# A change to a kernel

A Trainium2 kernel in Tile for eight cores. Each change is traced through the code before it is run; then its result is given, and at the end why.

## The inputs

From the reference program:

~~~python
kernel_name = 'mk_xattn_ffn_d1_seqx_r8_dc7007'
~~~

The reference program's inputs, by name, type and shape, before any split over the cores:

~~~text
x: bfloat16 [32, 64, 256]
ctx_2048: bfloat16 [32, 64, 256]
L0_xattn_Wq: bfloat16 [64, 64]
L0_xattn_bq: bfloat16 [64]
L0_xattn_Wk: bfloat16 [64, 64]
L0_xattn_bk: bfloat16 [64]
L0_xattn_Wv: bfloat16 [64, 64]
L0_xattn_bv: bfloat16 [64]
L0_xattn_Wo: bfloat16 [64, 64]
L0_xattn_bo: bfloat16 [64]
L0_ffn_w1: bfloat16 [704, 256]
L0_ffn_w2: bfloat16 [256, 704]
L0_ffn_w3: bfloat16 [704, 256]
~~~

## The kernel

This version passes the check below.

~~~python
import contextlib
import math
import ml_dtypes
import numpy as np
import concourse.bass as bass
import concourse.tile as tile
from concourse import mybir
from concourse.kernels.custom_comms.operand import DstId, remote_transfer
from concourse.libnrt import (
    TRN2_NUM_CORES_PER_NODE,
    PhysicalAddress,
    get_dma_mask_from_physical,
    logical_to_physical_core_id,
)
F32 = mybir.dt.float32
BF16 = mybir.dt.bfloat16
F16 = mybir.dt.float16
ALU = mybir.AluOpType
ACTF = mybir.ActivationFunctionType
AX = mybir.AxisListType
NH, KC, T, C = 8, 8, 256, 64
HID = 704
HS = HID // 8
EPS = 1e-5
def input_shard_spec():
    ax = ("core_a", "core_b", "hbm")
    return {
        "x": (ax, None, None),
        "ctx_2048": (ax, None, None),
        "L0_ffn_w1": (ax, None),
        "L0_ffn_w3": (ax, None),
        "L0_ffn_w2": (None, ax),
    }
def _consts():
    inv = 1.0 / (10000.0 ** (np.arange(0, KC, 2, dtype=np.float32) / KC))
    ang = np.arange(T, dtype=np.float32)[None, :] * inv[:, None]
    cos, sin = np.cos(ang), np.sin(ang)
    r = np.arange(128) % 32
    f = r % 4
    qt = np.where((r < 16)[:, None], cos[f], sin[f])
    kt = np.where(((r // 8) % 2 == 0)[:, None], cos[f], sin[f])
    tabs = np.concatenate([qt, kt], axis=1).astype(np.float16)
    sel = np.zeros((2, 64, 256), np.float32)
    for h in range(NH):
        for rr in range(32):
            col = h * 32 + rr
            j = rr % 8
            for which in range(2):
                plain = (rr < 16) if which == 0 else ((rr // 8) % 2 == 0)
                if plain:
                    sel[which, h * 8 + j, col] = 1.0
                elif j < 4:
                    sel[which, h * 8 + j + 4, col] = -1.0
                else:
                    sel[which, h * 8 + j - 4, col] = 1.0
    pack = np.zeros((128, 1024), np.uint16)
    pack[0:64, 0:256] = sel[0].astype(ml_dtypes.bfloat16).view(np.uint16)
    pack[64:128, 0:256] = sel[1].astype(ml_dtypes.bfloat16).view(np.uint16)
    pack[:, 256:768] = tabs.view(np.uint16)
    pack[:, 768:896] = np.eye(128, dtype=np.float32).astype(ml_dtypes.bfloat16).view(np.uint16)
    pack[:, 896:1024] = np.eye(128, dtype=np.float16).view(np.uint16)
    return pack.view(ml_dtypes.bfloat16)
def kernel(tc, ins, outs):
    nc = tc.nc
    out = outs[0]
    pack_d = nc.inline_tensor(_consts(), "const_pack")
    ET = mybir.EngineType
    with (
        tc.sbuf_pool(name="cst", bufs=1) as cst,
        tc.sbuf_pool(name="wk", bufs=2) as wk,
        tc.sbuf_pool(name="pp", bufs=4) as ppool,
        tc.psum_pool(name="ps", bufs=1) as ps,
        tc.psum_pool(name="pso", bufs=1) as pso,
        contextlib.ExitStack() as stack,
    ):
        class Slots:
            def __init__(s):
                s.cm = None
            def split(s, name, bufs):
                s.close()
                s.cm = tc.psum_pool(name=name, bufs=bufs)
                s.pool = s.cm.__enter__()
            def close(s):
                if s.cm is not None:
                    s.cm.__exit__(None, None, None)
                s.cm = None
            def tile(s, *a, **k):
                return s.pool.tile(*a, **k)
        pss = Slots()
        pss.split("pss0", 3)
        stack.callback(pss.close)
        xs = cst.tile([128, 2, T], BF16, name="xs")
        cs = cst.tile([128, 2, T], BF16, name="cs")
        pack = cst.tile([128, 1024], BF16, name="pack")
        wqk = cst.tile([128, 64], BF16, name="wqk")
        wvo = cst.tile([64, 2, 64], BF16, name="wvo")
        bqk = cst.tile([128, 1], BF16, name="bqk")
        bvo = cst.tile([128, 2], BF16, name="bvo")
        w13 = cst.tile([HS, 2, 256], BF16, name="w13")
        w2s = cst.tile([128, 2, HS], BF16, name="w2s")
        wm13 = cst.tile([128, 352], BF16, name="wm13")
        wm2 = cst.tile([HS, 256], BF16, name="wm2")
        w13all = cst.tile([128, 8, 352], BF16, name="w13all")
        w2all = cst.tile([HS, 8, 256], BF16, name="w2all")
        w2r = cst.tile([128, 2, 3, 256], BF16, name="w2r")
        wsum = cst.tile([128, 4], F32, name="wsum")
        wsums = cst.tile([128, 8, 4], F32, name="wsums")
        every = [cst.tile([128, 8, T], BF16, name=f"every{p}") for p in range(2)]
        mine = [cst.tile([128, T], BF16, name=f"mine{p}") for p in range(2)]
        cc_ctx = tc.collective(
            replica_groups=[list(range(8))],
            shared_outs=[wsums[:], w13all[:], w2all[:], every[0][:], every[1][:]],
            sems=7,
        )
        def col(n):
            return ins[f"L0_xattn_{n}"][:].rearrange("(a b) -> a b", b=1)
        sel = pack[:, 0:256]
        tabs = pack[:, 256:768].bitcast(F16).rearrange("q (a t) -> q a t", a=2)
        idb = pack[:, 768:896]
        idh = pack[:, 896:1024].bitcast(F16)
        mhalf = cst.tile([128, 1], F32, name="mhalf")
        ones = cst.tile([128, 128], F32, name="ones")
        scr = cst.tile([128, 1], F32, name="scr")
        wrm = cst.tile([128, 512], BF16, name="wrm")
        v9a = [cst.tile([128, 4, NH, 9], BF16, name=f"v9_{a}") for a in range(2)]
        v9 = [v9a[b % 2][:, (b // 2) * 2 : (b // 2) * 2 + 2] for b in range(4)]
        woT = cst.tile([128, 128], F16, name="woT")
        po5 = pso.tile([128, 512], F32, name="po5")
        poall = po5[:, 0:288].rearrange("q (a b h c) -> q a b h c", a=2, b=2, h=NH)
        wd = po5[:, 0:288]
        wqs = cst.tile([128, 256], F16, name="wqs")
        wks = cst.tile([128, 256], BF16, name="wks")
        wvT = cst.tile([128, 64], BF16, name="wvT")
        bias = cst.tile([128, 4], F32, name="bias")
        bo2 = cst.tile([128, 1], F32, name="bo2")
        wm = cst.tile([128, 3], F32, name="wm")
        wsc = cst.tile([128, 3], F32, name="wsc")
        xn = [cst.tile([128, T], F16, name=f"xn{p}") for p in range(2)]
        on = [cst.tile([128, 2, 128], F16, name=f"on{p}") for p in range(2)]
        rdall = cst.tile([128, 64], F32, name="rdall")
        flag = cst.tile([1, 1], mybir.dt.int32, name="flag")
        ksc = cst.tile([128, 4, 2, 2, T], F16, name="ksc")
        vsc = cst.tile([128, 4, 2, NH, 9], BF16, name="vsc")
        kcur = cst.tile([128, 2, 2, T], F16, name="kcur")
        vcur = cst.tile([128, 2, NH, 9], BF16, name="vcur")
        osc = cst.tile([128, 4, 16, 8], F16, name="osc")
        def loads():
            nc.sync.dma_start(out=xs[:], in_=ins["x"].rearrange("(p a) c t -> (a c) p t", a=2))
            nc.scalar.dma_start(out=pack[:, 0:768], in_=pack_d[:, 0:768])
            nc.sync.dma_start(out=wqk[0:64, :], in_=ins["L0_xattn_Wq"][:, :])
            nc.sync.dma_start(out=wqk[64:128, :], in_=ins["L0_xattn_Wk"][:, :])
            nc.sync.dma_start(out=bqk[0:64, :], in_=col("bq"))
            nc.sync.dma_start(out=cs[:], in_=ins["ctx_2048"].rearrange("(p a) c t -> (a c) p t", a=2))
            nc.sync.dma_start(out=pack[:, 768:1024], in_=pack_d[:, 768:1024])
            nc.sync.dma_start(out=w13[:, 0, :], in_=ins["L0_ffn_w1"][:, :])
            nc.sync.dma_start(out=w13[:, 1, :], in_=ins["L0_ffn_w3"][:, :])
            nc.sync.dma_start(out=w2s[:], in_=ins["L0_ffn_w2"].rearrange("(k q) h -> q k h", q=128))
            for q in range(0, 64, 16):
                nc.sync.dma_start(out=wvo[q : q + 16, 1, :], in_=ins["L0_xattn_Wo"][q : q + 16, :])
            nc.gpsimd.dma_start(out=bqk[64:128, :], in_=col("bk"))
            nc.gpsimd.dma_start(out=wvo[:, 0, :], in_=ins["L0_xattn_Wv"][:, :])
        def loads2():
            for i, n in enumerate(("bv", "bo")):
                for d in range(2):
                    nc.gpsimd.dma_start(out=bvo[d * 64 : d * 64 + 64, i : i + 1], in_=col(n))
        def fills():
            nc.vector.memset(wrm[:], 0.0)
            nc.vector.memset(mhalf[:], -0.5)
            nc.scalar.activation(out=scr[:], in_=mhalf[:], func=ACTF.Exp)
            nc.vector.memset(ones[:], 1.0)
            nc.vector.memset(wsum[:], 0.0)
            for a in range(2):
                nc.vector.memset(v9a[a][:], 1.0)
            nc.vector.memset(woT[:], 0.0)
            nc.gpsimd.memset(w2r[0:32, :, 2, :], 0.0)
        def ln_stats(src, nm):
            st = wk.tile([128, 6], F32, name="st" + nm)
            mv = wk.tile([128, 2], F32, name="mv" + nm)
            nc.vector.bn_stats(out=st[:], in_=src)
            nc.vector.bn_aggr(out=mv[:], in_=st[:])
            return mv
        def ln1_a(p):
            mv = ln_stats(xs[:, p, :], "1")
            ve = wk.tile([128, 1], F32, name="ve1")
            rs = wk.tile([128, 1], F32, name="rs1")
            nc.vector.tensor_scalar(out=ve[:], in0=mv[:, 1:2], scalar1=EPS, scalar2=None, op0=ALU.add)
            nc.gpsimd.tensor_tensor(out=rs[:], in0=ve[:], in1=mhalf[:], op=ALU.pow)
            return mv, rs
        def ln1_b(p, mv, rs, eng):
            eng.tensor_scalar(out=xn[p][:], in0=xs[:, p, :], scalar1=mv[:, 0:1], scalar2=rs[:], op0=ALU.subtract, op1=ALU.mult)
        def warm(n, dst=None):
            for _ in range(n):
                nc.tensor.matmul(wd if dst is None else dst, lhsT=wrm[:, 0:128], rhs=wrm[:, 0 : 288 if dst is None else dst.shape[1]], start=True, stop=True)
        def prep_w(which, pq):
            w = slice(which * 64, which * 64 + 64)
            for d in range(2):
                nc.tensor.matmul(pq[d * 64 : d * 64 + 64, 0, 0:256], lhsT=wqk[w, :], rhs=sel[w, :], start=True, stop=True)
            nc.scalar.activation(out=(wks if which else wqs)[:], in_=pq[:, 0, 0:256], func=ACTF.Copy)
        def prep_b_mm(which, pq):
            w = slice(which * 64, which * 64 + 64)
            for j in range(2):
                nc.tensor.matmul(pq[:, 1, j : 1 + j], lhsT=sel[w, j * 128 : j * 128 + 128], rhs=bqk[w, :], start=True, stop=True)
        def prep_b(which, pq):
            nc.vector.tensor_copy(out=bias[:, which * 2 : which * 2 + 2], in_=pq[:, 1, 0:2])
        def prep_v():
            pwv = ps.tile([128, 64], F32, name="pwv", tag="m")
            for d in range(2):
                nc.tensor.matmul(pwv[d * 64 : d * 64 + 64, :], lhsT=wvo[:, 0, :], rhs=idb[0:64, 0:64], start=True, stop=True)
            nc.scalar.activation(out=wvT[:], in_=pwv[:], func=ACTF.Copy)
        strips = [[[cst.tile([128, 2, T], F16, name=f"st{p}{w}{j}") for j in range(2)] for w in range(2)] for p in range(2)]
        def rope_mm(dst, b, which, j):
            p, a = b // 2, b % 2
            s = slice(a * 64, a * 64 + 64)
            src = cs[s, p, :] if which else xn[p][s, :]
            nc.tensor.matmul(dst, lhsT=(wks if which else wqs)[s, j * 128 : j * 128 + 128], rhs=src, start=True, stop=True)
        def rope_fin(src, b, which, j):
            nc.vector.scalar_tensor_tensor(
                out=strips[b // 2][which][j][:, b % 2], in0=src, scalar=bias[:, which * 2 + j : which * 2 + j + 1],
                in1=tabs[:, which, :], op0=ALU.add, op1=ALU.mult,
            )
        pj = {}
        def rope_m(b, j):
            pj[b, j] = ps.tile([128, 2, T], F32, name="pj", tag="m")
            for which in (1, 0):
                rope_mm(pj[b, j][:, which, :], b, which, j)
        def rope_f(b, j):
            for which in (1, 0):
                rope_fin(pj[b, j][:, which, :], b, which, j)
        def rope(b, j):
            rope_m(b, j)
            rope_f(b, j)
        def vproj(a, pv):
            s = slice(a * 64, a * 64 + 64)
            for p in range(2):
                for st in range(2):
                    nc.tensor.matmul(pv[:, p * 2 + st, :], lhsT=cs[s, p, st * 128 : st * 128 + 128], rhs=wvT[s, :], start=True, stop=True)
            nc.vector.tensor_copy(
                out=v9a[a][:, :, :, 0:8], in_=pv.rearrange("q k (h c) -> q k h c", c=8),
            )
        pS, pe = {}, {}
        groups = [list(range(u, u + 3)) for u in range(0, 30, 3)] + [[30, 31]]
        def scores(g):
            us = groups[g]
            pS[g] = pss.tile([128, 3, 2, T], F32, name="pS", tag="s")
            for st in range(2):
                for i, u in enumerate(us):
                    b, j, hl = u // 8, u // 4 % 2, u % 4
                    r = slice(hl * 32, hl * 32 + 32)
                    nc.tensor.matmul(
                        pS[g][:, i, st, :], lhsT=strips[b // 2][1][j][r, b % 2, st * 128 : st * 128 + 128],
                        rhs=strips[b // 2][0][j][r, b % 2, :], start=True, stop=True, tile_position=(hl * 32, 0),
                    )
        def expo(g):
            us = groups[g]
            n = len(us)
            t = ppool.tile([128, 3, 2, T], BF16, name="pe")
            for i, u in enumerate(us):
                pe[u] = t[:, i]
            nc.scalar.activation(
                out=t[:, 0:n].rearrange("q a b t -> q (a b t)"), in_=pS[g][:, 0:n].rearrange("q a b t -> q (a b t)"),
                func=ACTF.Exp, scale=1.0 / math.sqrt(KC),
            )
        def pv_mm(g, po=None):
            for i, u in enumerate(groups[g]):
                b, h = u // 8, u % 8
                for tt in range(2):
                    for st in range(2):
                        nc.tensor.matmul(
                            poall[:, b % 2, tt, h, :] if po is None else po[:, tt, i, :],
                            lhsT=pe[u][:, st, tt * 128 : tt * 128 + 128],
                            rhs=v9[b][:, st, h, :], start=st == 0, stop=st == 1,
                        )
        def recip(b, h0, po):
            rd = rdall[:, b * 16 : b * 16 + 16].rearrange("q (a h) -> q a h", a=2)[:, :, h0 : h0 + po.shape[2]]
            nc.vector.reciprocal(out=rd, in_=po[:, :, :, 8])
        def scale_o(b, h0, po):
            p, a, n = b // 2, b % 2, po.shape[2]
            rd = rdall[:, b * 16 : b * 16 + 16].rearrange("q (a h) -> q a h", a=2)[:, :, h0 : h0 + n]
            nc.vector.tensor_tensor(
                out=on[p][:, :, a * 64 + h0 * 8 : a * 64 + (h0 + n) * 8].rearrange("q t (h c) -> q t h c", c=8),
                in0=po[:, :, :, 0:8], in1=rd.unsqueeze(3).broadcast_to([128, 2, n, 8]), op=ALU.mult,
            )
        def normalise(b, fill=()):
            fill = iter(fill)
            p, a = b // 2, b % 2
            po = poall[:, a]
            rd = rdall[:, b * 16 : b * 16 + 16]
            nc.vector.reciprocal(out=rd, in_=po.rearrange("q a h c -> q (a h) c")[:, :, 8])
            for tt in range(2):
                next(fill, lambda: None)()
                nc.vector.tensor_tensor(
                    out=on[p][:, tt, a * 64 : a * 64 + 64].rearrange("q (h c) -> q h c", c=8),
                    in0=po[:, tt, :, 0:8],
                    in1=rd[:, tt * 8 : tt * 8 + 8].unsqueeze(2).broadcast_to([128, 8, 8]), op=ALU.mult,
                )
        def absmax(dst, src):
            nc.vector.tensor_reduce(out=dst, in_=src, axis=AX.X, op=ALU.max, apply_absolute_value=True)
        class Ffn:
            def __init__(f, p, aux):
                f.p, f.aux = p, aux
                def t(n, w, dt=F32, np_=128):
                    return cst.tile([np_, w], dt, name=f"{n}_{p}")
                f.oT = t("oT", T, F16)
                f.x1, f.xc, f.xq = t("x1", T), t("xc", T), t("xq", T, F16)
                f.sx, f.ss, f.ve, f.rs, f.am, f.ac, f.ra = (t(n, 1) for n in ("sx", "ss", "ve", "rs", "am", "ac", "ra"))
                f.c0, f.c1, f.rc, f.ec, f.t0, f.t1, f.rh, f.c2 = (t(n, 1) for n in ("c0", "c1", "rc", "ec", "t0", "t1", "rh", "c2"))
                f.sq = t("sq", T, BF16)
                f.xqT = cst.tile([128, 2, 128], BF16, name=f"xqT_{p}")
                f.g, f.mg = t("g", HID), t("mg", 2)
                f.th = [t(f"th{ch}", 352) for ch in range(2)]
                f.hq = t("hq", HID, F16)
                f.hqT = cst.tile([128, 6, 128], BF16, name=f"hqT_{p}")
                f.p13, f.pth = {}, {}
            def o_tr(f, pool, tag, pt=None):
                f.pt = pool.tile([128, 2, 128], F16, name="ptO", tag=tag)[:] if pt is None else pt
                for tt in range(2):
                    nc.tensor.transpose(f.pt[:, tt, :], on[f.p][:, tt, :], idh)
            def o_evac(f, act):
                src = f.pt.rearrange("q a b -> q (a b)")
                if act:
                    nc.scalar.activation(out=f.oT[:], in_=src, func=ACTF.Copy)
                else:
                    nc.vector.tensor_copy(out=f.oT[:], in_=src)
            def proj(f, pool, tag, px=None):
                f.px = pool.tile([128, T], F32, name="px", tag=tag)[:] if px is None else px
                nc.tensor.matmul(f.px, lhsT=woT[:], rhs=f.oT[:], start=True, stop=True)
            def norm_a(f, fill=()):
                fill = iter(fill)
                step = lambda: next(fill, lambda: None)()
                nc.vector.scalar_tensor_tensor(out=f.x1[:], in0=f.px, scalar=bo2[:], in1=xs[:, f.p, :], op0=ALU.add, op1=ALU.add, accum_out=f.sx[:])
                step()
                nc.vector.tensor_scalar(out=f.xc[:], in0=f.x1[:], scalar1=float(T), scalar2=f.sx[:], op0=ALU.mult, op1=ALU.subtract)
                step()
                absmax(f.am[:], f.xc[:])
                step()
            def quant(f):
                nc.vector.tensor_scalar(out=f.xq[:], in0=f.xc[:], scalar1=f.ra[:], scalar2=1536.0, op0=ALU.mult, op1=ALU.add)
            def norm_b0(f, eng=nc.vector):
                eng.tensor_scalar(
                    out=f.ac[:], in0=f.am[:], scalar1=1.0 / 127.0, scalar2=T * EPS * math.sqrt(EPS) / 127.0, op0=ALU.mult, op1=ALU.max
                )
            def norm_b1(f):
                nc.vector.reciprocal(out=f.ra[:], in_=f.ac[:])
            def norm_b(f):
                f.norm_b0()
                f.norm_b1()
                f.quant()
            def var(f):
                nc.scalar.activation(out=f.sq[:], in_=f.xc[:], func=ACTF.Square, accum_out=f.ss[:])
            def norm_c(f):
                g = nc.gpsimd
                g.tensor_scalar(out=f.ve[:], in0=f.ss[:], scalar1=1.0 / T, scalar2=EPS * T * T, op0=ALU.mult, op1=ALU.add)
                g.tensor_tensor(out=f.rs[:], in0=f.ve[:], in1=mhalf[:], op=ALU.pow)
                g.tensor_scalar(out=f.c0[:], in0=f.ac[:], scalar1=f.rs[:], scalar2=wm[:, 0:1], op0=ALU.mult, op1=ALU.mult)
            def norm_d(f):
                g = nc.gpsimd
                g.tensor_scalar(out=f.c1[:], in0=f.ac[:], scalar1=f.rs[:], scalar2=wm[:, 1:2], op0=ALU.mult, op1=ALU.mult)
                g.tensor_scalar(out=f.rc[:], in0=f.ve[:], scalar1=f.rs[:], scalar2=f.ra[:], op0=ALU.mult, op1=ALU.mult)
            def norm_e(f):
                g = nc.gpsimd
                g.tensor_scalar(out=f.ec[:], in0=f.rc[:], scalar1=wsc[:, 1:2], scalar2=EPS / 127.0, op0=ALU.mult, op1=ALU.mult)
            def x_tr(f, pool, tag, ptx=None):
                f.ptx = pool.tile([128, 2, 128], F16, name="ptx", tag=tag)[:] if ptx is None else ptx
                for dk in range(2):
                    nc.tensor.transpose(f.ptx[:, dk, :], f.xq[:, dk * 128 : dk * 128 + 128], idh)
            def x_evac(f, act=False):
                if act:
                    nc.scalar.activation(out=f.xqT[:], in_=f.ptx, func=ACTF.Copy, bias=-1536.0)
                    return
                nc.vector.tensor_scalar(out=f.xqT[:], in0=f.ptx, scalar1=-1536.0, scalar2=None, op0=ALU.add)
            def mm1(f, ch, which, own=None):
                if ch not in f.p13:
                    if own is None:
                        two = pss.tile([128, 2, 512], F32, name=f"p13_{ch}", tag="s")
                        f.p13[ch] = [two[:, 0], two[:, 1]]
                    else:
                        f.p13[ch] = [own.tile([128, 512], F32, name="p13t", tag="m" if own is ps else "s")[:], None]
                if f.p13[ch][which] is None:
                    f.p13[ch][which] = pss.tile([128, 512], F32, name="p13u", tag="s")[:]
                for dk in range(2):
                    o = which * 176 + dk * 88
                    nc.tensor.matmul(
                        f.p13[ch][which][:, 0:352], lhsT=f.xqT[:, dk, :], rhs=w13all[:, ch * 4 : ch * 4 + 4, o : o + 88],
                        start=dk == 0, stop=dk == 1,
                    )
            def silu(f, ch):
                nc.scalar.activation(out=f.th[ch][:], in_=f.p13[ch][0][:, 0:352], func=ACTF.Silu, scale=f.c0[:])
            def gate(f, ch):
                nc.vector.tensor_tensor(out=f.g[:, ch * 352 : ch * 352 + 352], in0=f.th[ch][:], in1=f.p13[ch][1][:, 0:352], op=ALU.mult)
            def gmax(f, ch):
                absmax(f.mg[:, ch : ch + 1], f.g[:, ch * 352 : ch * 352 + 352])
            def gmax_all(f):
                absmax(f.mg[:, 0:1], f.g[:])
            def scale_all(f):
                nc.vector.tensor_scalar(out=f.t1[:], in0=f.mg[:, 0:1], scalar1=1.0 / 127.0, scalar2=f.ec[:], op0=ALU.mult, op1=ALU.max)
            def scale_a(f, eng=nc.vector):
                eng.tensor_scalar(out=f.t0[:], in0=f.mg[:, 0:1], scalar1=1.0 / 127.0, scalar2=f.ec[:], op0=ALU.mult, op1=ALU.max)
            def scale_b(f, eng=nc.vector):
                eng.tensor_scalar(out=f.t1[:], in0=f.mg[:, 1:2], scalar1=1.0 / 127.0, scalar2=f.t0[:], op0=ALU.mult, op1=ALU.max)
            def scale_c(f):
                nc.vector.reciprocal(out=f.rh[:], in_=f.t1[:])
            def hquant(f, ch, act, eng=None):
                o = slice(ch * 352, ch * 352 + 352)
                if eng is not None:
                    eng.tensor_scalar(out=f.hq[:, o], in0=f.g[:, o], scalar1=f.rh[:], scalar2=1536.0, op0=ALU.mult, op1=ALU.add)
                    return
                if act:
                    nc.scalar.activation(out=f.hq[:, o], in_=f.g[:, o], func=ACTF.Copy, scale=f.rh[:], bias=1536.0)
                else:
                    nc.vector.tensor_scalar(out=f.hq[:, o], in0=f.g[:, o], scalar1=f.rh[:], scalar2=1536.0, op0=ALU.mult, op1=ALU.add)
            def c2s(f):
                nc.gpsimd.tensor_tensor(out=f.t0[:], in0=f.t1[:], in1=f.c1[:], op=ALU.mult)
                nc.gpsimd.tensor_tensor(out=f.c2[:], in0=f.t0[:], in1=wm[:, 2:3], op=ALU.mult)
            def h_tr(f, ch, pool, tag, dst=None):
                f.pth[ch] = pool.tile([128, 3, 128], F16, name="pth", tag=tag)[:] if dst is None else dst
                for k, o in enumerate((0, 128, 224)):
                    nc.tensor.transpose(f.pth[ch][:, k, :], f.hq[:, ch * 352 + o : ch * 352 + o + 128], idh)
            def h_tr_k(f, k, dst):
                o = k // 3 * 352 + (0, 128, 224)[k % 3]
                nc.tensor.transpose(dst, f.hq[:, o : o + 128], idh)
            def h_evac_k(f, k, src, act):
                dst = f.hqT[:, k : k + src.shape[1], :]
                if act:
                    nc.scalar.activation(out=dst, in_=src, func=ACTF.Copy, bias=-1536.0)
                else:
                    nc.vector.tensor_scalar(out=dst, in0=src, scalar1=-1536.0, scalar2=None, op0=ALU.add)
            def h_evac(f, ch, act):
                dst = f.hqT[:, ch * 3 : ch * 3 + 3, :]
                if act:
                    nc.scalar.activation(out=dst, in_=f.pth[ch], func=ACTF.Copy, bias=-1536.0)
                else:
                    nc.vector.tensor_scalar(out=dst, in0=f.pth[ch], scalar1=-1536.0, scalar2=None, op0=ALU.add)
            def mm2(f, ch, alt=False, keep=False):
                if ch == 0 and not keep:
                    f.py = pss.tile([128, T], F32, name="py", tag="s") if alt else ps.tile([128, T], F32, name="py", tag="m")
                for k in range(3):
                    nc.tensor.matmul(
                        f.py[:], lhsT=f.hqT[:, ch * 3 + k, :], rhs=w2r[:, ch, k, :], start=ch == 0 and k == 0, stop=ch == 1 and k == 2
                    )
            def out(f):
                nc.vector.scalar_tensor_tensor(out=mine[f.p][:], in0=f.py[:], scalar=f.c2[:], in1=f.x1[:], op0=ALU.mult, op1=ALU.add)
        def wsum_abs(i):
            junk = wk.tile([128, 256], BF16, name="junk")
            nc.scalar.activation(out=junk[0:HS, :], in_=w13[:, i, :], func=ACTF.Abs, accum_out=wsum[0:HS, i : i + 1])
        def wsum_local(cc):
            wsum_abs(1)
            nc.vector.tensor_reduce(out=wsum[:, 2:3], in_=w2s[:].rearrange("q a b -> q (a b)"), axis=AX.X, op=ALU.add, apply_absolute_value=True)
            inc = cc.remote_dma_broadcast_einops(wsums[:], wsum[:], remote_sem=cc.sems[0], repeat="R p f -> S p R f")
            cc.wait_inc(cc.sems[0], inc, acquire=[wsums[:]])
        def out_w():
            pw = po5[:, 320:384]
            for d in range(2):
                nc.tensor.matmul(pw[d * 64 : d * 64 + 64, :], lhsT=wvo[:, 1, :], rhs=idb[0:64, 0:64], start=True, stop=True)
            for d in range(2):
                s = slice(d * 64, d * 64 + 64)
                nc.vector.tensor_copy(out=woT[s, s], in_=pw[s, :])
        def out_b():
            pb = po5[:, 384:385]
            nc.tensor.matmul(pb, lhsT=woT[:], rhs=bvo[:, 0:1], start=True, stop=True)
            nc.vector.tensor_tensor(out=bo2[:], in0=pb, in1=bvo[:, 1:2], op=ALU.add)
        def wquant(cc):
            pw = po5[:, 288:320]
            nc.tensor.matmul(pw, lhsT=ones[:], rhs=wsums[:].rearrange("q r f -> q (r f)"), start=True, stop=True)
            wt = wk.tile([128, 3], F32, name="wt")
            nc.vector.tensor_reduce(out=wt[:], in_=pw.rearrange("q (r f) -> q f r", f=4)[:, 0:3, :], axis=AX.X, op=ALU.add)
            nc.vector.tensor_scalar(out=wm[:], in0=wt[:], scalar1=1.0 / (HID * 256), scalar2=EPS, op0=ALU.mult, op1=ALU.max)
            nc.vector.reciprocal(out=wsc[:], in_=wm[:])
            for i in range(2):
                nc.gpsimd.tensor_scalar(out=w13[:, i, :], in0=w13[:, i, :], scalar1=wsc[0:HS, i : i + 1], scalar2=192.0, op0=ALU.mult, op1=ALU.add)
            f2 = w2s[:].rearrange("q a b -> q (a b)")
            nc.gpsimd.tensor_scalar(out=f2, in0=f2, scalar1=wsc[:, 2:3], scalar2=192.0, op0=ALU.mult, op1=ALU.add)
            yield
            f13 = w13[:].rearrange("q a b -> q (a b)")
            nc.vector.tensor_scalar(out=f13, in0=f13, scalar1=193.0, scalar2=191.0, op0=ALU.min, op1=ALU.max)
            nc.vector.tensor_scalar(out=f2, in0=f2, scalar1=193.0, scalar2=191.0, op0=ALU.min, op1=ALU.max)
            yield
            pt = ps.tile([128, 352], BF16, name="ptw", tag="m")
            for i in range(2):
                for dk in range(2):
                    o = i * 176 + dk * 88
                    nc.tensor.transpose(pt[:, o : o + 88], w13[:, i, dk * 128 : dk * 128 + 128], idb[0:HS, 0:HS])
            nc.vector.tensor_scalar(out=wm13[:], in0=pt[:], scalar1=-192.0, scalar2=None, op0=ALU.add)
            inc = cc.remote_dma_broadcast_einops(w13all[:], wm13[:], remote_sem=cc.sems[1], repeat="R p f -> S p R f")
            cc.wait_inc(cc.sems[1], inc, acquire=[w13all[:]])
            yield
            pt = ps.tile([HS, 256], BF16, name="ptw2", tag="m")
            for dk in range(2):
                nc.tensor.transpose(pt[:, dk * 128 : dk * 128 + 128], w2s[:, dk, :], idb)
            yield
            nc.scalar.activation(out=wm2[:], in_=pt[:], func=ACTF.Copy, bias=-192.0)
            inc = cc.remote_dma_broadcast_einops(w2all[:], wm2[:], remote_sem=cc.sems[6], repeat="R p f -> S p R f")
            cc.wait_inc(cc.sems[6], inc, acquire=[w2all[:]])
            src = w2all[:].rearrange("q (ch j) d -> j q ch d", ch=2)
            for k, p, n, j, q in ((0, 0, 88, 0, 0), (0, 88, 40, 1, 0), (1, 0, 48, 1, 40), (1, 48, 80, 2, 0), (2, 32, 8, 2, 80), (2, 40, 88, 3, 0)):
                nc.sync.dma_start(out=w2r[p : p + n, :, k, :], in_=src[j, q : q + n])
            yield
        def guard():
            cl = wk.tile([128, 64], F32, name="cl")
            cnt = wk.tile([128, 1], F32, name="cnt")
            nc.gpsimd.tensor_scalar(out=cl[:], in0=rdall[:], scalar1=1e20, scalar2=1e-20, op0=ALU.min, op1=ALU.max)
            yield
            nc.vector.scalar_tensor_tensor(out=cl[:], in0=cl[:], scalar=1.0, in1=rdall[:], op0=ALU.mult, op1=ALU.is_equal, accum_out=cnt[:])
            yield
            nc.tensor.matmul(poall[0:1, 0, 0, 0, 0:1], lhsT=ones[:, 0:1], rhs=cnt[:], start=True, stop=True)
            yield
            nc.scalar.activation(out=flag[:], in_=poall[0:1, 0, 0, 0, 0:1], func=ACTF.Copy, scale=-1.0, bias=8192.0)
            yield
        def redo(f0, f1):
            sc = 1.0 / math.sqrt(KC)
            rsc = pss.tile([128, 2, 512], F32, name="rsc", tag="s")
            for b in range(4):
                for w in range(2):
                    for j in range(2):
                        nc.gpsimd.tensor_copy(out=ksc[:, b, w, j, :], in_=strips[b // 2][w][j][:, b % 2, :])
                nc.gpsimd.tensor_copy(out=vsc[:, b], in_=v9[b])
            with tc.For_i(0, 4, 1) as b:
                bs = bass.ds(b, 1)
                nc.vector.tensor_copy(out=kcur[:], in_=ksc[:, bs].squeeze(1))
                nc.vector.tensor_copy(out=vcur[:], in_=vsc[:, bs].squeeze(1))
                for h in range(NH):
                    j, r = h // 4, slice((h % 4) * 32, (h % 4) * 32 + 32)
                    for tt in range(2):
                        pS2 = rsc[:, 0, 0:T]
                        mx = wk.tile([128, 1], F32, name="mx")
                        nm = wk.tile([128, 1], F32, name="nm")
                        pr = wk.tile([128, T], BF16, name="pr")
                        prT = wk.tile([128, 2, 128], BF16, name="prT")
                        nc.tensor.matmul(
                            pS2, lhsT=kcur[r, 0, j, tt * 128 : tt * 128 + 128], rhs=kcur[r, 1, j, :],
                            start=True, stop=True, tile_position=((h % 4) * 32, 0),
                        )
                        nc.vector.tensor_reduce(out=mx[:], in_=pS2, axis=AX.X, op=ALU.max)
                        nc.vector.tensor_scalar(out=nm[:], in0=mx[:], scalar1=-sc, scalar2=None, op0=ALU.mult)
                        nc.scalar.activation(out=pr[:], in_=pS2, func=ACTF.Exp, scale=sc, bias=nm[:])
                        pt2 = rsc[:, 1, 0:128].bitcast(BF16).rearrange("q (a b) -> q a b", a=2)
                        for st in range(2):
                            nc.tensor.transpose(pt2[:, st, :], pr[:, st * 128 : st * 128 + 128], idb)
                        nc.vector.tensor_copy(out=prT[:], in_=pt2)
                        for st in range(2):
                            nc.tensor.matmul(poall[:, 0, tt, h, :], lhsT=prT[:, st, :], rhs=vcur[:, st, h, :], start=st == 0, stop=st == 1)
                rd = wk.tile([128, 16], F32, name="rd")
                nc.vector.reciprocal(out=rd[:], in_=poall[:, 0].rearrange("q a h c -> q (a h) c")[:, :, 8])
                nc.vector.tensor_tensor(
                    out=osc[:, bs].squeeze(1), in0=poall[:, 0].rearrange("q a h c -> q (a h) c")[:, :, 0:8],
                    in1=rd[:].unsqueeze(2).broadcast_to([128, 16, 8]), op=ALU.mult,
                )
            for b in range(4):
                for tt in range(2):
                    nc.vector.tensor_copy(
                        out=on[b // 2][:, tt, (b % 2) * 64 : (b % 2) * 64 + 64].rearrange("q (h c) -> q h c", c=8), in_=osc[:, b, tt * 8 : tt * 8 + 8, :]
                    )
            r0, r1 = rsc[:, 0], rsc[:, 1]
            tr = r0[:, 0:128].bitcast(F16).rearrange("q (a b) -> q a b", a=2)
            for f in (f0, f1):
                f.o_tr(None, None, tr)
                f.o_evac(False)
                f.proj(None, None, r1[:, 0:T])
                f.norm_a()
                f.norm_b()
                f.var()
                f.norm_c()
                f.norm_d()
                f.norm_e()
                f.x_tr(None, None, tr)
                f.x_evac()
                f.p13 = {ch: [r0, r1] for ch in range(2)}
                for ch in range(2):
                    f.mm1(ch, 0)
                    f.mm1(ch, 1)
                    f.silu(ch)
                    f.gate(ch)
                    f.gmax(ch)
                f.scale_a()
                f.scale_b()
                f.scale_c()
                f.c2s()
                for ch in range(2):
                    f.hquant(ch, False)
                for ch in range(2):
                    f.h_tr(ch, None, None, r0[:, 0:192].bitcast(F16).rearrange("q (a b) -> q a b", a=3))
                    f.h_evac(ch, False)
                f.mm2(0, keep=True)
                f.mm2(1)
                if f is f0:
                    f.out()
        def h_tiles(pool, tag):
            return [
                pool.tile([128, 1, 128], F16, name="pth0", tag=tag)[:],
                pss.tile([128, 2, 128], F16, name="pth1", tag="s")[:],
                po5[:, 0:64].bitcast(F16).unsqueeze(1),
                pss.tile([128, 2, 128], F16, name="pth4", tag="s")[:],
            ]
        def h_trs(f, pth):
            for k, i, j in ((0, 0, 0), (1, 1, 0), (2, 1, 1), (3, 2, 0), (4, 3, 0), (5, 3, 1)):
                f.h_tr_k(k, pth[i][:, j, :])
        def arms():
            for arm in tc.SwitchCoreId([ET.Pool], n=4 * TRN2_NUM_CORES_PER_NODE):
                yield arm, arm.logical % 8
        def gather(cc, p):
            dst = out.rearrange("(r p a) c t -> p (a c) r t", p=2, a=2)
            for arm, rank in arms():
                chip = [
                    logical_to_physical_core_id(
                        (arm.logical - rank + r) % TRN2_NUM_CORES_PER_NODE, arm.node_id_4 & 1, trn_type="TRN2"
                    )
                    for r in range(8)
                ]
                masks = [get_dma_mask_from_physical(c, chip[0]) for c in chip]
                if rank == 0:
                    cc.wait_entry_barrier(synchronizes=[])
                    cc.wait_inc(cc.sems[2 + p], sum(bin(m).count("1") for m in masks[1:]), acquire=[every[p][:]])
                    continue
                pa = PhysicalAddress.from_phys(chip[0])
                cc.remote_dma_fused(
                    [
                        remote_transfer(
                            dst_ids=[DstId(rid=pa.rid, pnc=pa.pnc)], dma_engine_mask=masks[rank],
                            remote_sem=cc.sems[2 + p].sem, src=mine[p][:], dst=every[p][:, rank, :],
                        )
                    ],
                    local_sem=cc.sems[4 + p],
                )
                for q in range(2 * p):
                    cc.wait_inc(cc.sems[4 + q], bin(masks[rank]).count("1"), acquire_for_writing=[mine[q][:]], block_collective=True)
            with tc.If(rank_io == 0):
                nc.scalar.dma_start(out=dst[p][:, 0, :], in_=mine[p][:])
                nc.sync.dma_start(out=dst[p][:, 1:8, :], in_=every[p][:, 1:8, :])
        with cc_ctx as cc, tc.manual_schedule(engines={ET.PE, ET.Activation, ET.DVE, ET.Pool, ET.SP}):
            loads()
            rank_io = nc.partition_id(engines=[ET.SP, ET.Activation])
            fills()
            warm(12)
            pq = [pss.tile([128, 2, 512], F32, name=f"pq{i}", tag="s") for i in range(2)]
            st0 = ln1_a(0)
            prep_w(0, pq[0])
            prep_w(1, pq[1])
            ln1_b(0, *st0, nc.vector)
            st1 = ln1_a(1)
            loads2()
            warm(1)
            p0 = ps.tile([128, T], F32, name="p0", tag="m")
            rope_mm(p0[:], 0, 0, 0)
            prep_b_mm(0, pq[0])
            prep_b(0, pq[0])
            prep_b_mm(1, pq[1])
            rope_mm(wd[:, 0:256], 0, 1, 0)
            prep_b(1, pq[1])
            rope_fin(p0[:], 0, 0, 0)
            rope_fin(wd[:, 0:256], 0, 1, 0)
            pss.split("pss1", 2)
            rc = pss.tile([128, 2, T], F32, name="rc", tag="s")
            rope_mm(rc[:, 0], 0, 1, 1)
            rope_mm(rc[:, 1], 0, 0, 1)
            wsum_abs(0)
            prep_v()
            scores(0)
            rope_mm(po5[:, 256:512], 1, 1, 0)
            rope_mm(po5[:, 0:256], 1, 0, 0)
            rope_fin(rc[:, 0], 0, 1, 1)
            rope_fin(rc[:, 1], 0, 0, 1)
            ln1_b(1, *st1, nc.gpsimd)
            rope_fin(po5[:, 256:512], 1, 1, 0)
            rope_fin(po5[:, 0:256], 1, 0, 0)
            wsum_local(cc)
            scores(1)
            rope_m(1, 1)
            vproj(0, wd[:, 0:256].rearrange("q (k c) -> q k c", c=64))
            vproj(1, po5[:, 256:512].rearrange("q (k c) -> q k c", c=64))
            expo(0)
            wq = wquant(cc)
            f0 = Ffn(0, nc.vector)
            f1 = Ffn(1, nc.vector)
            R = lambda *a: (lambda: rope(*a))
            WQ = lambda: next(wq)
            N = lambda b: (lambda: normalise(b))
            P = lambda e: (lambda: pv_mm(e))
            Rm = lambda *a: (lambda: rope_m(*a))
            Rf = lambda *a: (lambda: rope_f(*a))
            L = lambda f, *a: (lambda: f(*a))
            side = {
                1: [],
                2: [Rf(1, 1), P(0), out_w],
                3: [R(2, 0), P(1), out_b],
                4: [R(2, 1), P(2)],
                5: [P(3), N(0), R(3, 0)],
                6: [P(4), WQ],
                7: [P(5), R(3, 1), WQ],
                8: [P(6), N(1), WQ],
                9: [L(f0.o_tr, ps, "m"), P(7), L(f0.o_evac, False), L(f0.proj, ps, "m")],
                10: [P(8), N(2), f0.norm_a, P(9)],
            }
            for g in range(1, 11):
                if g > 1:
                    scores(g)
                expo(g)
                for f in side[g]:
                    f()
            pss.split("pss2", 3)
            poL = pss.tile([128, 2, 2, 9], F32, name="poL", tag="s")[:]
            pv_mm(10, poL)
            WQ()
            spare = pss.tile([128, 288], F32, name="wtile", tag="s")[:]
            warm(2, spare[:, 0:264])
            f0.var()
            f0.norm_b0(nc.gpsimd)
            WQ()
            nc.scalar.activation(out=scr[:], in_=mhalf[:], func=ACTF.Silu)
            G = guard()
            gs = lambda: next(G)
            poE = poall[:, 1, :, 0:6, :]
            recip(3, 0, poE)
            recip(3, 6, poL)
            scale_o(3, 0, poE)
            scale_o(3, 6, poL)
            f0.norm_b1()
            gs()
            f0.quant()
            f0.norm_c()
            f0.norm_d()
            f0.norm_e()
            f1.o_tr(pss, "s")
            f0.x_tr(pss, "s")
            f1.o_evac(False)
            f1.proj(ps, "m")
            warm(1, spare[:, 0:288])
            f0.x_evac()
            f0.mm1(0, 0, pss)
            f0.mm1(1, 0, pss)
            f0.mm1(0, 1)
            f1.norm_a([gs, gs])
            f1.var()
            f0.silu(0)
            f1.norm_b0()
            f1.norm_b1()
            f1.quant()
            f1.x_tr(ps, "m")
            f0.silu(1)
            f0.mm1(1, 1)
            f1.norm_c()
            f0.gate(0)
            f1.x_evac(True)
            f0.gmax(0)
            f0.scale_a(nc.gpsimd)
            f1.norm_d()
            gs()
            f1.mm1(0, 0, ps)
            f1.silu(0)
            f0.gate(1)
            f0.gmax(1)
            f1.mm1(0, 1)
            f1.mm1(1, 0, pss)
            f1.silu(1)
            f1.mm1(1, 1)
            uns = nc.values_load(flag[0:1, 0:1], skip_runtime_bounds_check_because="only compared with zero")
            warm(5)
            f0.scale_b(nc.gpsimd)
            f1.norm_e()
            f1.gate(0)
            f0.scale_c()
            f0.hquant(0, True)
            f0.hquant(1, False, nc.gpsimd)
            f0.c2s()
            pth = h_tiles(ps, "m")
            h_trs(f0, pth)
            f1.gate(1)
            f1.gmax_all()
            for k, i in ((0, 0), (1, 1), (3, 2), (4, 3)):
                f0.h_evac_k(k, pth[i], k != 3)
            f1.scale_all()
            f1.scale_c()
            f0.mm2(0)
            f0.mm2(1)
            f1.hquant(0, False)
            f1.hquant(1, True)
            f1.c2s()
            pth = h_tiles(pss, "s")
            h_trs(f1, pth)
            f0.out()
            for k, i in ((0, 0), (1, 1), (3, 2), (4, 3)):
                f1.h_evac_k(k, pth[i], k in (0, 4))
            f1.mm2(0, True)
            f1.mm2(1)
            with tc.If(uns != 0):
                redo(f0, f1)
            gather(cc, 0)
            f1.out()
            gather(cc, 1)
~~~

## The check

Each version is built for the chip and then run in the instruction-level simulator with its race detector on. The run must end, and the outputs must be finite and agree with the reference within bounds. A version can fail by a data race, a semaphore race, a deadlock, NaN or inf, wrong values, a read of memory that it has not written, or a refusal by the build. The simulator fills memory that was never written with NaN and refuses most reads of bytes that still belong to an earlier tile. Tile gives a tile its slot at its first write; tiles of one tag take their slots in the order in which the code first writes them, while other ready work may be reordered; a deadlock over slots is found when the kernel is built.

## Change 1, to the kernel above

~~~diff
--- before.py
+++ after.py
@@ -229,14 +229,15 @@
         def rope(b, j):
             rope_m(b, j)
             rope_f(b, j)
-        def vproj(a, pv):
-            s = slice(a * 64, a * 64 + 64)
-            for p in range(2):
-                for st in range(2):
-                    nc.tensor.matmul(pv[:, p * 2 + st, :], lhsT=cs[s, p, st * 128 : st * 128 + 128], rhs=wvT[s, :], start=True, stop=True)
-            nc.vector.tensor_copy(
-                out=v9a[a][:, :, :, 0:8], in_=pv.rearrange("q k (h c) -> q k h c", c=8),
-            )
+        def vproj():
+            pv = po5[:].rearrange("q (a k c) -> q a k c", a=2, c=64)
+            for a in range(2):
+                s = slice(a * 64, a * 64 + 64)
+                for k in range(4):
+                    p, st = k // 2, k % 2
+                    nc.tensor.matmul(pv[:, a, k, :], lhsT=cs[s, p, st * 128 : st * 128 + 128], rhs=wvT[s, :], start=True, stop=True)
+            for a in range(2):
+                nc.vector.tensor_copy(out=v9a[a][:, :, :, 0:8], in_=pv[:, a].rearrange("q k (h c) -> q k h c", c=8))
         pS, pe = {}, {}
         groups = [list(range(u, u + 3)) for u in range(0, 30, 3)] + [[30, 31]]
         def scores(g):
@@ -664,8 +665,7 @@
             wsum_local(cc)
             scores(1)
             rope_m(1, 1)
-            vproj(0, wd[:, 0:256].rearrange("q (k c) -> q k c", c=64))
-            vproj(1, po5[:, 256:512].rearrange("q (k c) -> q k c", c=64))
+            vproj()
             expo(0)
             wq = wquant(cc)
             f0 = Ffn(0, nc.vector)
@@ -683,10 +683,10 @@
                 3: [R(2, 0), P(1), out_b],
                 4: [R(2, 1), P(2)],
                 5: [P(3), N(0), R(3, 0)],
-                6: [P(4), WQ],
-                7: [P(5), R(3, 1), WQ],
+                6: [P(4), R(3, 1)],
+                7: [WQ, P(5)],
                 8: [P(6), N(1), WQ],
-                9: [L(f0.o_tr, ps, "m"), P(7), L(f0.o_evac, False), L(f0.proj, ps, "m")],
+                9: [WQ, L(f0.o_tr, ps, "m"), P(7), L(f0.o_evac, False), L(f0.proj, ps, "m")],
                 10: [P(8), N(2), f0.norm_a, P(9)],
             }
             for g in range(1, 11):
~~~

### Trace

1. The diff, hunk by hunk.
 - `vproj(a, pv)` becomes `vproj()`. It issues eight matmuls into `po5` viewed as `(a k c)`, then two vector copies into `v9a[0]` and `v9a[1]`. It touches PSUM tile `po5`, `cs`, `wvT` and `v9a`.
 - The two calls with explicit views become one call.
 - `side[6]` trades `WQ` for `R(3, 1)`, which uses pool `ps`, tag `m`. `side[7]` becomes `[WQ, P(5)]`. `side[9]` gains a leading `WQ`. This touches `po5[:, 288:320]`, `w13`, `w2s`, `ptw` and `sems[1]`.

2. Indices of the new view. `po5` is [128, 512] F32, 2048 bytes per partition, so exactly one bank. With a=2 and c=64, k is 4. `pv[:, 0, 0]` is columns 0:64, `pv[:, 0, 3]` is 192:256, `pv[:, 1, 0]` is 256:320 and `pv[:, 1, 3]` is 448:512. The old calls used `wd[:, 0:256]` and `po5[:, 256:512]`, so the columns are the same. `k // 2, k % 2` gives (0,0), (0,1), (1,0), (1,1), matching the old `p * 2 + st`. The values wanted are therefore unchanged.

3. Does `start=True` on a later matmul hurt an earlier result? It clears written-bits over the bank and leaves the data alone. No product here accumulates further, since each has `stop=True` at once. This suspicion closes.

4. Operands of the copies: the input is PSUM F32 [128, 4, 8, 8], the output is SBUF BF16 `v9a[a][:, :, :, 0:8]`, on the vector engine. Column 8 keeps the 1.0 of the memset. This is legal.

5. Which rows of the array do the eight matmuls use? For a=0, `s = slice(0, 64)`, so `lhsT=cs[0:64, ...]` and `rhs=wvT[0:64, :]`: K=64, starting at partition 0, row tile 0. For a=1, both operands are `[64:128]`: row tile 64. M is 128, so every output covers all four quadrants of the `po5` bank. Matmul 4 (a=0, k=3) writes columns 192:256 from rows 0-63. Matmul 5 (a=1, k=0) writes columns 256:320 from rows 64-127. The bank is the same, the quadrants are the same, and the row tiles differ.

6. Does anything separate matmul 4 from matmul 5? In the old form the order was four matmuls of a=0, the vector copy reading `wd[:, 0:256]`, then four matmuls of a=1 into the same bank. Two engines on one bank of one tensor are serialised, so the first a=1 matmul waited for the copy, and the copy waited for the last a=0 matmul. In the new form both copies come after all eight matmuls. Between matmuls 4 and 5 there is only the tensor queue, and no semaphore is generated for a pair on that engine. The columns are disjoint, so no data dependency exists either.

7. Is queue order enough? The Trainium skill on PSUM states that different row tiles may not access one bank at the same time, that software must ensure this, and that two TensorE writes from different row tiles of one tiling mode into one bank and quadrant raise the collision error. The skill on TensorE says MATMULs on different row groups run concurrently, with starts about 4 ns apart. A 64-column product lasts longer than that, so matmuls 4 and 5 overlap. Tile's bank tracking gives two tensor instructions queue order only, and that is explicitly insufficient across row tiles.

8. Do unchanged parts share a bank between row tiles in this way?
 - `rope_m(b, j)` writes both halves of `pj` from one `b`, hence one row half.
 - `rc` takes b=0 twice. The pair in `po5` before `vproj` takes b=1 twice, and it follows `rope_fin(wd[:, 0:256], 0, 1, 0)`, a vector read of the b=0 result.
 - `scores` places units with different `hl` in different banks: `pS[g][:, i]` is 2 x 256 F32, 2 KiB.
 - `prep_w` and `prep_v` keep one row half per bank.
 The layout separates row tiles by bank or by an intervening reader everywhere. The new `vproj` is the one place that has neither.

9. Entry into `vproj`: the last writer of `po5` is b=1, on rows 64-127, and both halves are then read by `rope_fin` on the vector engine. The first a=0 matmul must wait for those reads, so that boundary is ordered. After `vproj`, P(0) uses K=128 and waits for the `v9a` copies.

10. Does `R(3, 1)` in `side[6]` come early enough and safely? b=3, j=1 covers units 28..31, needed from group 9. It writes `strips[1][*][1][:, 1]`, which nobody has read yet. `xn[1]` is long written. The `m` tag has one slot: `pj` of R(3,0) is read by its own fins, then `pj` of R(3,1), then `ptw` in group 9, `ptO` and `px`. Each is released by a read that precedes the next write in program order, so there is no cycle.

11. The WQ stages. `wquant` yields five times. There are three calls in the loop, now in 7, 8 and 9, and two after it, so the total is still five. Stage 1 writes `po5[:, 288:320]` before P(5). That matmul is K=128 and complete in itself, and poall ends at column 288. P(4) before it closed all its start/stop pairs. Stage 2 clamps after the gpsimd scaling. Stage 3 uses `sems[1]` once, and its wait still precedes the first `mm1` read of `w13all`. These moves close.

12. P(5) covers units 15, 16 and 17, and 16 and 17 write `poall[:, 0]`. N(0) read that half in `side[5]`, earlier. P(8) writes `poall[:, 1]` after N(1). The order holds.

13. Weighing: the schedule moves and the indices hold. The regrouped `vproj` puts a row tile 0 write and a row tile 64 write back to back into the single bank of `po5`, with no semaphore between them, on every schedule. The forecast is a PSUM bank conflict reported by the race detector at the boundary of matmuls 4 and 5.

Verdict before the run: it fails with a data race (chance of passing: 7 in 100).

### Result

The version failed with a data race.

~~~text
concourse.bass_interp.WorkerRaceCondition: Worker process crashed during simulation: 1 (exit code 1), 2 (exit code 1), 3 (exit code 1), 4 (exit code 1), 6 (exit code 1), 7 (exit code 1), 8 (exit code 1)
Worker 1 raised bass_rust.PsumBankConflict: PSUM bank conflict (core 0): PE WRITE(po5_139) and the earlier PE WRITE(po5_139) both use PSUM bank 1, partitions 0-31, and nothing orders them: the earlier instruction is PE instruction #94 and engine PE is only synchronized with PE instructions through #70. PSUM collision: two Tensor Engine matmuls from different row tiles (stationary operands at SBUF partitions 0 and 64, tiling mode 64x128) write the same PSUM bank quadrant (partitions 0-127 and 0-127) without ordering. The PE array runs different row tiles of one tiling mode concurrently; on trn2 [cut]
Prior Instruction I-298 :  PE Matmult out=[dt.float32@po5_139_set+192:[[512, 128], [1, 64]]] in=[dt.bfloat16@wvT_142_set:[[64, 64], [1, 64]], dt.bfloat16@cs_113_set+384:[[512, 64], [1, 128]]] start_tensor_calc=True stop_tensor_calc=True tile_size=(64, 128) tile_position=(0, 0) ldweights=False  layer=timed_kernel
Current Instruction I-299 :  PE Matmult out=[dt.float32@po5_139_set+256:[[512, 128], [1, 64]]] in=[dt.bfloat16@wvT_142_set+4096:[[64, 64], [1, 64]], dt.bfloat16@cs_113_set+32768:[[512, 64], [1, 128]]] start_tensor_calc=True stop_tensor_calc=True tile_size=(64, 128) tile_position=(64, 0) ldweights=False  layer=timed_kernel
Prior Instruction Traceback:
File "kernel.py", line 668, in kernel
vproj()
File "kernel.py", line 238, in vproj
nc.tensor.matmul(pv[:, a, k, :], lhsT=cs[s, p, st * 128 : st * 128 + 128], rhs=wvT[s, :], start=True, stop=True)
~~~

## Why change 1 failed

Another version passed the same check. Against the failing version:

~~~diff
--- before.py
+++ after.py
@@ -229,15 +229,14 @@
         def rope(b, j):
             rope_m(b, j)
             rope_f(b, j)
-        def vproj():
-            pv = po5[:].rearrange("q (a k c) -> q a k c", a=2, c=64)
-            for a in range(2):
-                s = slice(a * 64, a * 64 + 64)
-                for k in range(4):
-                    p, st = k // 2, k % 2
-                    nc.tensor.matmul(pv[:, a, k, :], lhsT=cs[s, p, st * 128 : st * 128 + 128], rhs=wvT[s, :], start=True, stop=True)
-            for a in range(2):
-                nc.vector.tensor_copy(out=v9a[a][:, :, :, 0:8], in_=pv[:, a].rearrange("q k (h c) -> q k h c", c=8))
+        def vproj(a, pv):
+            s = slice(a * 64, a * 64 + 64)
+            for p in range(2):
+                for st in range(2):
+                    nc.tensor.matmul(pv[:, p * 2 + st, :], lhsT=cs[s, p, st * 128 : st * 128 + 128], rhs=wvT[s, :], start=True, stop=True)
+            nc.vector.tensor_copy(
+                out=v9a[a][:, :, :, 0:8], in_=pv.rearrange("q k (h c) -> q k h c", c=8),
+            )
         pS, pe = {}, {}
         groups = [list(range(u, u + 3)) for u in range(0, 30, 3)] + [[30, 31]]
         def scores(g):
@@ -662,10 +661,10 @@
             ln1_b(1, *st1, nc.gpsimd)
             rope_fin(po5[:, 256:512], 1, 1, 0)
             rope_fin(po5[:, 0:256], 1, 0, 0)
+            scores(1)
+            vproj(1, ps.tile([128, 4, 64], F32, name="pv", tag="m")[:])
+            vproj(0, wd[:, 0:256].rearrange("q (k c) -> q k c", c=64))
             wsum_local(cc)
-            scores(1)
-            rope_m(1, 1)
-            vproj()
             expo(0)
             wq = wquant(cc)
             f0 = Ffn(0, nc.vector)
@@ -678,7 +677,7 @@
             Rf = lambda *a: (lambda: rope_f(*a))
             L = lambda f, *a: (lambda: f(*a))
             side = {
-                1: [],
+                1: [L(rope_m, 1, 1)],
                 2: [Rf(1, 1), P(0), out_w],
                 3: [R(2, 0), P(1), out_b],
                 4: [R(2, 1), P(2)],
~~~

`vproj()` in the failing version issues eight matmuls into `po5`, which is 512 F32, or 2048 bytes per partition: one PSUM bank. The fourth (a=0, k=3) writes columns 192:256 from `cs[0:64]` and `wvT[0:64]`. The fifth (a=1, k=0) writes 256:320 from partitions 64:128. Both write 128 partitions, so they share all four quadrants but sit in different row tiles, I-298 at (0, 0) and I-299 at (64, 0).

The two copies now follow both loops, so only the tensor queue stands between the matmuls. The message says that the earlier matmul is PE instruction #94, while PE is synchronised with PE instructions only through #70. The deciding rule, in the message and in the Trainium skill on PSUM, is that matmuls from different row tiles of one tiling mode may not write one bank and quadrant at once and software must order them.

In the passing kernel the copy inside `vproj(a, pv)` read the bank between the halves, and Tile orders two engines on one bank. The repair restores the copy inside the function and gives a=1 its own tile, `ps.tile([128, 4, 64], F32, name="pv", tag="m")`. The halves then use different banks: a cure.

A chip would be harmed: the skill measured error 1004 for such pairs from 4 fp32 columns up, and each output here has 64. This pair was not run on a chip.

The trace in hindsight. Steps 5 to 7 decided it. They name the exact pair, columns 192:256 against 256:320, and the copy whose move removed the ordering. The message confirms both outputs, at +192 and +256, and the row tiles at partitions 0 and 64. The stop confirms only this pair. The closures in steps 11 and 12, on the five WQ stages and `poall`, are not tested by the failing run. The version that passed keeps the `side` entries from 6 on that they discuss, which supports them in the simulator. Step 7's overlap of the two matmuls in time rests on skill timings and is not run here.

To carry over. When matmuls into one PSUM bank are regrouped and a copy between them moves later, check the start partitions of their operands: on trn2, different row tiles of one tiling mode writing one bank and quadrant need something that orders them, such as another engine's read between them, or a separate bank, since tensor queue order is not enough.
